# Selective state-space block with layer norms and block-quantised gated feed-forward

A Trainium2 kernel in raw Bass, and a series of changes to it. Each change is traced through the code, then its result is given.

The kernel works through eight tiles of 512 rows as a three-stage pipeline: each `step` runs the front of tile t, the back of tile t - 1 and the feed-forward of tile t - 2. `run` issues two steps, then a `Fori` loop with two steps per pass, then two more. Each of the five engines has its own program, and they are ordered only by semaphores wrapped in `Event`, where `at(item, n)` turns a tile index and a position inside the tile into a count. Matmuls and transposes write named PSUM banks, the scalar and vector engines read them out, and the gpsimd engine does masks, gating and the rescale of quantised blocks. The sync engine loads rows and weights and stores finished chunks out of the pair `xr[0]`, `xr[1]`.

## The inputs

The reference program's inputs, by name, type and shape:

~~~text
L0_attn_x: float32 [4, 1024, 256]
L0_attn_W_in: float32 [1024, 256]
L0_attn_conv_w: float32 [512, 1, 4]
L0_attn_conv_b: float32 [512]
L0_attn_W_x: float32 [32, 512]
L0_attn_W_dt: float32 [16, 512]
L0_attn_b_dt: float32 [16]
L0_attn_A_log: float32 [16]
L0_attn_D: float32 [512]
L0_attn_W_out: float32 [256, 512]
L0_ffn_w_gate: float32 [704, 256]
L0_ffn_w_up: float32 [704, 256]
L0_ffn_w_down: float32 [256, 704]
~~~

## The kernel

This version passes the check below. Parts that the changes do not touch are left out, as marked.

~~~python
from contextlib import ExitStack
import concourse.bass as bass
import concourse.mybir as mybir
import numpy as np
F32 = mybir.dt.float32
ACT = mybir.ActivationFunctionType
ALU = mybir.AluOpType
AX = mybir.AxisListType
P = 128
BATCH, SEQ, DM = 4, 1024, 256
DI = 512
NS = 16
TAPS = 4
FF = 704
BLK = 16
EPS = 1e-5
TILE = 512
NT = BATCH * SEQ // TILE
NC = TILE // P
KD = DM // P
ME = DI // P
SUB = 16
NSUB = P // SUB
FK = (FF + P - 1) // P
FLAST = FF - (FK - 1) * P
FPAD = FK * P
GW = [256, 256, FF - 512]
NG = len(GW)
QX = NC * DM
XB, HB = QX // BLK, FF // BLK
BCROWS = 80
BIG = float(2 ** 22)
LOW = 1.5 * BIG
TIE = 1.0 + 2.0 ** -22
CONSTS = {}
_at = 0
for _name, _n in (("ident", P), ("k_mask", P), ("q_mask", P), ("d_mask", P), ("g_lo", P), ("g_hi", P),
                  ("block", P), ("sel_lo", SUB), ("sel_hi", SUB), ("state_sel", NS), ("k_one", TILE), ("q_one", TILE)):
    CONSTS[_name] = (_at, _at + _n)
    _at += _n
NCONST = _at
PARAMS = {}
_at = 0
for _name, _n in (("conv_w", ME * TAPS), ("conv_b", ME), ("D", ME), ("A_log", 1), ("b_dt", 1)):
    PARAMS[_name] = (_at, _at + _n)
    _at += _n
NPARAM = _at
CONV_DONE = [2 * TAPS * (m // 2) + 2 * (TAPS - 1) + m % 2 + 1 for m in range(ME)]
class Event:
    def __init__(self, nc, ctx, name, per, setup=0):
        self.sem = ctx.enter_context(nc.semaphore(name))
        self.per = per
        self.setup = setup
    def at(self, item, n):
        return item * self.per + n + self.setup
def wait(engine, event, item, n):
    value = event.at(item, n)
    if not isinstance(value, int) or value > 0:
        engine.wait_ge(event.sem, value)
def build(nc, x, w_in_t, w_bc_t, w_out_t, w_gu, w_down, params, consts, out):
    x_v = x.rearrange("(t c p) d -> t p c d", c=NC, p=P)
    out_v = out.rearrange("(t c p) d -> t p c d", c=NC, p=P)
    ctx = ExitStack()
    with ctx:
        def sb(name, shape, dt=F32):
            return ctx.enter_context(nc.sbuf_tensor(name, shape, dt))
        def bank(name):
            return ctx.enter_context(nc.psum_tensor(name, [P, 512], F32))
        def event(name, per, setup=0):
            return Event(nc, ctx, name, per, setup)
        cst = sb("cst", [P, NCONST])
        prm = sb("prm", [P, NPARAM])
        carrier = sb("carrier", [P, 1])
        neg_a = sb("neg_a", [P, 1])
        win_t = sb("win_t", [P, KD, 2 * DI])
        wbc_t = sb("wbc_t", [P, ME, BCROWS])
        wout_t = sb("wout_t", [P, ME, DM])
        wgu_t = sb("wgu_t", [P, KD, NG, 512])
        wd_t = sb("wd_t", [P, FK, DM])
        def const(name):
            return cst[:, CONSTS[name][0]:CONSTS[name][1]]
        def param(name):
            return prm[:, PARAMS[name][0]:PARAMS[name][1]]
        ident = const("ident")
        xf = [sb(f"xf{j}", [P, NC, DM]) for j in range(2)]
        xr = [sb(f"xr{j}", [P, NC, DM]) for j in range(2)]
        xn_t = sb("xn_t", [P, KD, TILE])
        xi = sb("xi", [P, ME, TAPS - 1 + TILE])
        u = [sb(f"u{j}", [P, ME, TILE]) for j in range(2)]
        gz = [sb(f"gz{j}", [P, ME, TILE]) for j in range(2)]
# ... lines 91 to 104 left out
        q0s = sb("q0s", [NS, TILE])
        ones = sb("ones", [NS, P])
        kk = [sb(f"kk{j}", [P, TILE]) for j in range(2)]
        z_lo = [sb(f"z_lo{j}", [P, TILE]) for j in range(2)]
# ... lines 109 to 122 left out
        QSH = {"x": XB, "h": HB}
        qsrc = {q: sb(f"{q}q_src", [P, n, BLK]) for q, n in QSH.items()}
        qnrm = {q: sb(f"{q}q_nrm", [P, n, BLK]) for q, n in QSH.items()}
        qabs = {q: sb(f"{q}q_abs", [P, n, BLK]) for q, n in QSH.items()}
        qsum = {q: sb(f"{q}q_sum", [P, n, BLK]) for q, n in QSH.items()}
        qmax = {q: sb(f"{q}q_max", [P, n]) for q, n in QSH.items()}
        qneg = {q: sb(f"{q}q_neg", [P, n]) for q, n in QSH.items()}
# ... lines 130 to 137 left out
        ffn_b = [bank("ffn0"), bank("ffn1")]
        consts_in = event("consts_in", 16)
        wproj_in = event("wproj_in", 16)
        wx_in = event("wx_in", 16)
# ... lines 142 to 155 left out
        proj_read = event("proj_read", 2 * ME + 1)
        conv = event("conv", ME * TAPS + 1)
        u_ready = event("u_ready", ME)
        soft_act = event("soft_act", 4)
# ... lines 160 to 163 left out
        scans = event("scans", 5)
        factors = event("factors", 6)
        ut_ps = event("ut_ps", NC)
        ut_ready = event("ut_ready", NC)
# ... lines 168 to 179 left out
        q_max = {q: event(f"{q}q_max_e", 1) for q in "xh"}
        q_scale = {q: event(f"{q}q_scale_e", 3) for q in "xh"}
        q_norm = {q: event(f"{q}q_norm_e", 1) for q in "xh"}
        q_abs = {q: event(f"{q}q_abs_e", 1) for q in "xh"}
        q_round = {q: event(f"{q}q_round_e", 2) for q in "xh"}
        q_done = {q: event(f"{q}q_done_e", 1) for q in "xh"}
        WX, WH = 3, 2
        w_ps = event("w_ps", 1)
        w_ready = event("w_ready", 1)
        xq_ps = event("xq_ps", KD)
        xq_ready = event("xq_ready", KD)
        gu_ps = event("gu_ps", NG * NC)
        sg_ready = event("sg_ready", NG * NC)
        h_mul = event("h_mul", NG * NC)
        hq_ps = event("hq_ps", 2 * NC)
        hq_ready = event("hq_ready", 3 * NC)
        down_ps = event("down_ps", NC)
        out_ready = event("out_ready", NC, setup=1)
        w_gu_v = [w_gu[i].rearrange("p (b k) -> p b k", k=BLK) for i in range(WX)]
        w_down_v = [w_down[i].rearrange("p (b k) -> p b k", k=BLK) for i in range(WH)]
        block = ctx.enter_context(nc.Block())
        def run(engine, step):
            step(0, 0, True, False, False)
            step(0, 1, True, True, False)
            with engine.Fori(1, NT // 2) as p:
                step(p, 0, True, True, True)
                step(p, 1, True, True, True)
            step(NT // 2, 0, False, True, True)
            step(NT // 2, 1, False, False, True)
        @block.sync
        def _(sp):
            sp.dma_start(cst[:], consts).then_inc(consts_in.sem, 16)
            sp.dma_start(xf[0][:], x_v[0]).then_inc(xf_in[0].sem, 16)
            sp.dma_start(prm[:], params).then_inc(consts_in.sem, 16)
            sp.dma_start(win_t[:], w_in_t).then_inc(wproj_in.sem, 16)
            sp.dma_start(wbc_t[:], w_bc_t).then_inc(wproj_in.sem, 16)
# ... lines 216 to 218 left out
            def weights():
                for i in range(1, WX):
                    if i < WH:
                        wait(sp, q_norm["h"], i, 0)
                        sp.dma_start(qsrc["h"][:], w_down_v[i]).then_inc(wh_in.sem, 16)
                    wait(sp, w_ready, 4 * i - 2, 0)
                    sp.dma_start(qsrc["x"][:], w_gu_v[i]).then_inc(wx_in.sem, 16)
            def step(p, j, front, back, ffn, follows=True):
# ... lines 227 to 230 left out
                for c in range(NC):
                    if ffn:
                        wait(sp, out_ready, t - 2, c + 1)
                        sp.dma_start(out_v[t - 2][:, c, :], xr[j][:, c, :]).then_inc(out_sent[c].sem, 16)
                    if front:
# ... lines 236 to 238 left out
                    if c == 2 and front:
                        wait(sp, proj_read, t, 6)
                        wait(sp, factors, t - 1, 6)
                        wait(sp, masked, t - 1, 6)
                        for r in range(3):
# ... lines 244 to 260 left out
        def _(pe):
            pe.wait_ge(consts_in.sem, 32)
            def transpose_x(t, j, t0_free, t1_free):
                for k, free in ((0, t0_free), (1, t1_free)):
                    if k == 0:
                        wait(pe, normed[0], t, 1)
                    if free:
                        wait(pe, *free)
                    for c in range(NC):
                        last = pe.transpose(tr_b[k][:, c * P:(c + 1) * P], xf[j][:, c, k * P:(k + 1) * P], ident)
                    last.then_inc(xn_ps.sem, 1)
            def project(t, j, m, pos):
                b = proj_b[(pos + j) % 2]
                if pos == 0:
                    wait(pe, xn_ready, t, KD)
                wait(pe, proj_read, t, pos - 1)
                for k in range(KD):
                    last = pe.matmul(b[:], win_t[:, k, m * P:(m + 1) * P], xn_t[:, k, :],
                                     start=k == 0, stop=k == KD - 1)
                last.then_inc(proj_ps.sem, 1)
            def project_bc(t, j, pos):
                b = proj_b[(pos + j) % 2]
                wait(pe, proj_read, t, pos - 1)
                for m in range(ME):
                    wait(pe, u_ready, t, m + 1)
                    last = pe.matmul(b[0:BCROWS, :], wbc_t[:, m, :], u[j][:, m, :],
                                     start=m == 0, stop=m == ME - 1)
                last.then_inc(proj_ps.sem, 1)
            def chunk_transpose(t, j, c, free):
                wait(pe, *free)
                for m in range(ME):
                    last = pe.transpose(tr_b[0][:, m * P:(m + 1) * P], u[j][:, m, c * P:(c + 1) * P], ident)
                last.then_inc(ut_ps.sem, 1)
            def chunk_m(t, j, c, free):
                s = slice(c * P, (c + 1) * P)
                wait(pe, factors, t, 6)
                wait(pe, *free)
                pe.matmul(tr_b[1][:, 0:P + NS], kk[j][:, s], qq[j][:, c, :], start=True, stop=True)
                pe.matmul(tr_b[1][:, P + NS:P + NS + SUB], z_lo[j][:, s], const("sel_lo"), start=True, stop=False)
                pe.matmul(tr_b[1][:, P + NS:P + NS + SUB], z_hi[j][:, s], const("sel_hi"),
                          start=False, stop=True).then_inc(m_ps.sem, 1)
# ... lines 302 to 317 left out
            def chunk_state(t, c, free):
                wait(pe, *free)
                wait(pe, hs_ready, t, 2 * c + 2)
                for m in range(ME):
                    last = pe.transpose(tr_b[0][0:NS, m * P:(m + 1) * P], hs_t[:, m, :], ident)
                last.then_inc(hs_ps.sem, 1)
            def chunk_out(t, c, free):
                wait(pe, *free)
                wait(pe, yg_ready, t, c + 1)
                for m in range(ME):
                    last = pe.matmul(tr_b[1][:, 0:DM], yg[:, m, :], wout_t[:, m, :], start=m == 0, stop=m == ME - 1)
                last.then_inc(o_ps.sem, 1)
            def transpose_xq(t, t0_free, t1_free):
                src = qout["x"][:].rearrange("p b k -> p (b k)")
                for k, free in ((0, t0_free), (1, t1_free)):
                    if k == 0:
                        wait(pe, q_done["x"], t + WX, 1)
                    wait(pe, *free)
                    for c in range(NC):
                        last = pe.transpose(tr_b[k][:, c * P:(c + 1) * P],
                                            src[:, c * DM + k * P:c * DM + (k + 1) * P], ident)
                    last.then_inc(xq_ps.sem, 1)
            def gate_up(t, c):
                for g in range(NG):
                    if g == 0:
                        wait(pe, xq_ready, t, KD)
                    elif g == 1:
                        wait(pe, out_ready, t, c)
                    else:
                        wait(pe, h_mul, t, NG * c + 1)
                    for k in range(KD):
                        last = pe.matmul(ffn_b[g % 2][:, 0:2 * GW[g]], xq_t[:, k, c * P:(c + 1) * P],
                                         wgu_t[:, k, g, 0:2 * GW[g]], start=k == 0, stop=k == KD - 1)
                    last.then_inc(gu_ps.sem, 1)
            def hq_transposes(done, bank_a_free, bank_b_free, done_a, done_b):
                src = qout["h"][:].rearrange("p b k -> p (b k)")
                wait(pe, *done)
                wait(pe, *bank_a_free)
                for k in range(4):
                    last = pe.transpose(ffn_b[1][:, k * P:(k + 1) * P], src[:, k * P:(k + 1) * P], ident)
                last.then_inc(done_a, 1)
                wait(pe, *bank_b_free)
                pe.transpose(ffn_b[0][:, 0:P], src[:, 4 * P:5 * P], ident)
                pe.transpose(ffn_b[0][0:FLAST, P:2 * P], src[:, 5 * P:FF], ident).then_inc(done_b, 1)
            def down(t, c):
                hq_transposes((q_done["h"], WH + NC * t + c, 1), (h_mul, t, NG * c + 2), (h_mul, t, NG * c + 3),
                              hq_ps.sem, hq_ps.sem)
                wait(pe, hq_ready, t, 3 * c + 3)
                for k in range(FK):
                    n = P if k < FK - 1 else FLAST
                    last = pe.matmul(ffn_b[1][:, 0:DM], hq_t[0:n, k, :], wd_t[0:n, k, :],
                                     start=k == 0, stop=k == FK - 1)
                last.then_inc(down_ps.sem, 1)
            def weights():
                n = 0
                src = qout["x"][:].rearrange("p b k -> p (b k)")
                for i in range(WX):
                    wait(pe, q_done["x"], i, 1)
                    for half in range(2):
                        wait(pe, w_ready, n, 0)
                        for r in range(2):
                            for k in range(KD):
                                col = (2 * half + r) * DM + k * P
                                last = pe.transpose(ffn_b[n % 2][:, (KD * r + k) * P:(KD * r + k + 1) * P],
                                                    src[:, col:col + P], ident)
                        last.then_inc(w_ps.sem, 1)
                        n += 1
                    if i < WH:
                        hq_transposes((q_done["h"], i, 1), (w_ready, n, 0), (w_ready, n, 0), w_ps.sem, w_ps.sem)
                        n += 2
# ... lines 388 to 437 left out
        def _(act):
            def ln_root(n, t):
                wait(act, stats[n], t, 2)
                wait(act, newton[n], t, 0)
                act.activation(lnt[n][:, 0, :], lnm[n][:, :, 1], ACT.Ln, bias=EPS).then_inc(lnexp[n].sem, 1)
                wait(act, lnexp[n], t, 1)
                act.activation(lnt[n][:, 1, :], lnt[n][:, 0, :], ACT.Exp, scale=-0.5).then_inc(lnexp[n].sem, 1)
            def x_transposed(t):
                for k in range(KD):
                    wait(act, xn_ps, t, k + 1)
                    act.activation(xn_t[:, k, :], tr_b[k][:], ACT.Copy).then_inc(xn_ready.sem, 1)
            def read_xi(t, j, m):
                wait(act, proj_ps, t, m + 1)
                wait(act, conv, t, 0)
                act.activation(xi[:, m, TAPS - 1:], proj_b[(m + j) % 2][:], ACT.Copy).then_inc(proj_read.sem, 1)
            def read_z(t, j, m, pos):
                wait(act, proj_ps, t, pos + 1)
                wait(act, yg_ready, t - 2, NC)
                act.activation(gz[j][:, m - ME, :], proj_b[(pos + j) % 2][:], ACT.Silu).then_inc(proj_read.sem, 1)
            def read_bc(t, j, pos):
                wait(act, proj_ps, t, pos + 1)
                wait(act, rep_in, t, 0)
                act.activation(bcs[:], proj_b[(pos + j) % 2][0:BCROWS, :], ACT.Identity,
                               bias=param("b_dt")[0:BCROWS, :]).then_inc(proj_read.sem, 1)
            def silu_u(t, j, m):
                wait(act, conv, t, CONV_DONE[m])
                act.activation(u[j][:, m, :], u[j][:, m, :], ACT.Silu).then_inc(u_ready.sem, 1)
            def softplus(t):
# ... lines 466 to 476 left out
            def decay(t):
                wait(act, soft_dve, t, 3)
                wait(act, masked, t, 0)
                wait(act, scans, t, 0)
                act.activation(da[:, 0:TILE], expo[:], ACT.Exp, scale=neg_a[:, 0:1]).then_inc(da_ready.sem, 1)
            def chunk_copies(t, c):
                wait(act, ut_ps, t, c + 1)
                wait(act, y_ps, t, 2 * c)
                act.activation(u_t[:], tr_b[0][:], ACT.Copy).then_inc(ut_ready.sem, 1)
                wait(act, m_ps, t, c + 1)
                act.activation(m_t[:], tr_b[1][:, 0:P + NS], ACT.Copy).then_inc(m_base.sem, 1)
            def chunk_state(t, c):
                wait(act, hs_ps, t, c)
                for b in range(2):
                    wait(act, y_ps, t, 2 * c + b + 1)
                    src = y_b[b][:, 0:2 * (P + NS)].rearrange("p (m n) -> p m n", m=2)[:, :, P:P + NS]
                    act.activation(hs_t[:, 2 * b:2 * b + 2, :], src, ACT.Copy).then_inc(hs_ready.sem, 1)
            def xq_transposed(t):
                for k in range(KD):
                    wait(act, xq_ps, t, k + 1)
                    act.activation(xq_t[:, k, :], tr_b[k][:], ACT.Copy).then_inc(xq_ready.sem, 1)
            def gates(t, c):
                for g in range(NG):
                    wait(act, gu_ps, t, NG * c + g + 1)
                    act.activation(sg[:, 256 * g:256 * g + GW[g]], ffn_b[g % 2][:, 0:GW[g]],
                                   ACT.Silu).then_inc(sg_ready.sem, 1)
            def magnitude(q, n):
                wait(act, q_norm[q], n, 1)
                wait(act, q_round[q], n, 0)
                act.activation(qabs[q][:], qnrm[q][:], ACT.Abs, scale=BIG).then_inc(q_abs[q].sem, 1)
            def hq_copies(dst, w, a, b, ready):
                wait(act, *a)
                act.activation(dst[:, 0:4, w:w + P], ffn_b[1][:].rearrange("p (k n) -> p k n", k=4),
                               ACT.Copy).then_inc(ready, 1)
                wait(act, *b)
                act.activation(dst[:, 4, w:w + P], ffn_b[0][:, 0:P], ACT.Copy).then_inc(ready, 1)
                act.activation(dst[0:FLAST, 5, w:w + P], ffn_b[0][0:FLAST, P:2 * P], ACT.Copy).then_inc(ready, 1)
            def hq_transposed(t, c):
                hq_copies(hq_t, 0, (hq_ps, t, 2 * c + 1), (hq_ps, t, 2 * c + 2), hq_ready.sem)
            def weights():
                n = ready = 0
                for i in range(WX):
                    magnitude("x", i)
                    if i < WH:
                        magnitude("h", i)
                    for half in range(2):
                        wait(act, w_ps, n + 1, 0)
                        for r in range(2):
                            row = 4 * i + 2 * half + r
                            up, row = divmod(row, FK)
                            g = row // 2
                            w = min(P, GW[g] - (row % 2) * P)
                            o = up * GW[g] + (row % 2) * P
                            src = ffn_b[n % 2][:, KD * r * P:KD * (r + 1) * P].rearrange("p (k n) -> p k n", k=KD)
                            last = act.activation(wgu_t[:, :, g, o:o + w], src[:, :, 0:w], ACT.Copy)
                        last.then_inc(w_ready.sem, 1)
                        n += 1
                    if i < WH:
                        wait(act, w_ps, n + 1, 0)
                        act.activation(wd_t[:, 0:4, i * P:(i + 1) * P],
                                       ffn_b[1][:].rearrange("p (k n) -> p k n", k=4), ACT.Copy).then_inc(w_ready.sem, 1)
                        wait(act, w_ps, n + 2, 0)
                        act.activation(wd_t[:, 4, i * P:(i + 1) * P], ffn_b[0][:, 0:P], ACT.Copy)
                        act.activation(wd_t[0:FLAST, 5, i * P:(i + 1) * P], ffn_b[0][0:FLAST, P:2 * P],
                                       ACT.Copy).then_inc(w_ready.sem, 1)
                        n += 2
# ... lines 543 to 577 left out
                            read_z(t, j, m, m + 1)
                    if ffn:
                        magnitude("h", WH + NC * g + c)
                if front or back:
                    act.preload_act_table_set("natural_log_exp_and_others")
                if front:
                    softplus(t)
                if back:
                    ln_root(1, b)
                if front:
                    decay(t)
                if back:
                    magnitude("x", WX + b)
                if ffn:
                    hq_transposed(g, NC - 1)
                if not ffn and not back:
                    weights()
            act.wait_ge(consts_in.sem, 32)
            act.preload_act_table_set("natural_log_exp_and_others")
            act.activation(neg_a[:], param("A_log"), ACT.Exp).then_inc(nega_set.sem, 1)
            act.wait_ge(nega_set.sem, 1)
            act.activation(neg_a[:], neg_a[:], ACT.Copy, scale=-1.0).then_inc(nega_set.sem, 1)
            act.wait_ge(nega_set.sem, 2)
            run(act, step)
        @block.vector
        def _(dve):
            def ln_stats(n, t, src):
                for c in range(NC):
                    last = dve.bn_stats(lns[n][:, c, :], src[:, c, :])
                last.then_inc(stats[n].sem, 1)
                wait(dve, stats[n], t, 1)
                dve.memset(carrier[:], 0.0)
                for c in range(NC):
                    last = dve.bn_aggr(lnm[n][:, c, :], lns[n][:, c, :])
                last.then_inc(stats[n].sem, 1)
            def ln_apply(n, t, src, dst):
                r = lnt[n][:, 1, :]
                a, b2 = lnt[n][:, 2, :], lnt[n][:, 3, :]
                wait(dve, lnexp[n], t, 2)
                dve.scalar_tensor_tensor(a, lnm[n][:, :, 1], EPS, r, ALU.add, ALU.mult).then_inc(newton[n].sem, 1)
                wait(dve, newton[n], t, 1)
                dve.tensor_tensor(b2, a, r, ALU.mult).then_inc(newton[n].sem, 1)
                wait(dve, newton[n], t, 2)
                dve.tensor_scalar(a, b2, -0.5, 1.5, ALU.mult, ALU.add).then_inc(newton[n].sem, 1)
                wait(dve, newton[n], t, 3)
                dve.tensor_tensor(b2, a, r, ALU.mult).then_inc(newton[n].sem, 1)
                wait(dve, newton[n], t, 4)
                for c in range(NC):
                    last = dve.tensor_scalar(dst[:, c, :], src[:, c, :], lnm[n][:, c, 0:1], lnt[n][:, 3, c:c + 1],
                                             ALU.subtract, ALU.mult)
                last.then_inc(normed[n].sem, 1)
            def convolve(t, j, pair):
                for i in range(TAPS):
                    for n, m in enumerate(pair):
                        k = TAPS - 1 - i
                        w = param("conv_w")[:, m * TAPS + k:m * TAPS + k + 1]
                        src = xi[:, m, k:k + TILE]
                        if i == 0:
                            wait(dve, proj_read, t, m + 1)
                            if m == 0:
                                wait(dve, ut_ps, t - 2, NC)
                                wait(dve, conv, t - 1, ME * TAPS + 1)
                            dve.tensor_scalar(u[j][:, m, :], src, w, param("conv_b")[:, m:m + 1],
                                              ALU.mult, ALU.add).then_inc(conv.sem, 1)
                        else:
                            wait(dve, conv, t, 2 * TAPS * (m // 2) + 2 * (i - 1) + n + 1)
                            dve.scalar_tensor_tensor(u[j][:, m, :], src, w, u[j][:, m, :],
                                                     ALU.mult, ALU.add).then_inc(conv.sem, 1)
            def history(t, j):
                hist = xi[:, :, 0:TAPS - 1]
                wait(dve, conv, t, ME * TAPS)
                if j == 0:
                    dve.tensor_copy(hist, xi[:, :, TILE:TILE + TAPS - 1]).then_inc(conv.sem, 1)
                else:
                    dve.memset(hist, 0.0).then_inc(conv.sem, 1)
            def delta(t):
                wait(dve, soft_act, t, 4)
                dve.scalar_tensor_tensor(onep[:], onep[:], 1.0, expo[:], ALU.subtract,
                                         ALU.subtract).then_inc(soft_dve.sem, 1)
                dve.scalar_tensor_tensor(lnw[:], rep[:, 0, :], 0.0, lnw[:], ALU.max, ALU.add).then_inc(soft_dve.sem, 1)
                wait(dve, soft_dve, t, 2)
                dve.tensor_tensor(expo[:], lnw[:], onep[:], ALU.subtract).then_inc(soft_dve.sem, 1)
                wait(dve, soft_dve, t, 3)
                wait(dve, factors, t, 0)
                dve.tensor_tensor(db[:], expo[:], rep[:, 1, :], ALU.mult).then_inc(db_ready.sem, 1)
            def decay_factors(t, j):
                rev = slice(None, None, -1)
                cc = rep[:, 2, :]
                wait(dve, da_ready, t, 1)
                wait(dve, factors, t, 0)
                wait(dve, y_ps, t - 2, 2 * NC)
                for c in range(NC):
                    last = dve.tensor_tensor_scan(q0s[:, c * P:(c + 1) * P], da[0:NS, c * P:(c + 1) * P], ones[:],
                                                  1.0, ALU.mult, ALU.mult)
                last.then_inc(scans.sem, 1)
                wait(dve, masked, t, 1)
                dve.tensor_tensor_scan(kk[j][:, rev], da_k[:, rev], const("k_one")[:, rev], 0.0,
                                       ALU.mult, ALU.add).then_inc(scans.sem, 1)
                wait(dve, masked, t, 2)
                dve.tensor_tensor_scan(qs[:], da_q[:], const("q_one"), 0.0, ALU.mult, ALU.add).then_inc(scans.sem, 1)
                wait(dve, masked, t, 5)
                dve.tensor_tensor_scan(z_lo[j][:, rev], da_d[:, rev], c_lo[:, rev], 0.0,
                                       ALU.mult, ALU.add).then_inc(scans.sem, 1)
                wait(dve, masked, t, 6)
                dve.tensor_tensor_scan(z_hi[j][:, rev], da_d[:, rev], c_hi[:, rev], 0.0,
                                       ALU.mult, ALU.add).then_inc(scans.sem, 1)
                wait(dve, scans, t, 1)
                dve.tensor_tensor(q0[j][:], q0s[:], cc[0:NS, :], ALU.mult).then_inc(factors.sem, 1)
                dve.tensor_copy(dend[j][:], q0s[:].rearrange("n (c p) -> n c p", p=P)[:, :, P - 1]).then_inc(factors.sem, 1)
                wait(dve, scans, t, 2)
                wait(dve, db_ready, t, 1)
                dve.tensor_tensor(kk[j][:], kk[j][:], db[:], ALU.mult).then_inc(factors.sem, 1)
                wait(dve, scans, t, 3)
                dve.tensor_tensor(qq[j][:, :, 0:P], qs[:].rearrange("n (c p) -> n c p", p=P),
                                  c_q[:].rearrange("n (c p) -> n c p", p=P), ALU.mult).then_inc(factors.sem, 1)
                wait(dve, scans, t, 4)
                dve.tensor_tensor(z_lo[j][:], z_lo[j][:], db[:], ALU.mult).then_inc(factors.sem, 1)
                wait(dve, scans, t, 5)
                dve.tensor_tensor(z_hi[j][:], z_hi[j][:], db[:], ALU.mult).then_inc(factors.sem, 1)
            def chunk_m(t, c):
                wait(dve, m_base, t, c + 1)
                within = tr_b[1][:, P + NS:P + NS + SUB].unsqueeze(1).broadcast_to([P, NSUB, SUB])
                dve.tensor_tensor(m_in[:].rearrange("p (i s) -> p i s", i=NSUB), within,
                                  const("block").rearrange("p (i s) -> p i s", i=NSUB), ALU.mult).then_inc(m_within.sem, 1)
                wait(dve, m_within, t, c + 1)
                dve.tensor_tensor(m_t[:, 0:P], m_t[:, 0:P], m_in[:], ALU.add).then_inc(m_ready.sem, 1)
            def chunk_y(t, j, c):
                wait(dve, hs_ready, t, 2 * c + 2)
                wait(dve, yg_ready, t, c)
                for m in range(ME):
                    o = (m % 2) * (P + NS)
                    last = dve.scalar_tensor_tensor(yd[:, m, :], u[j][:, m, c * P:(c + 1) * P], param("D")[:, m:m + 1],
                                                    y_b[m // 2][:, o:o + P], ALU.mult, ALU.add)
                last.then_inc(yd_ready.sem, 1)
            def chunk_state(t, j, c):
                wait(dve, hs_ps, t, c + 1)
                if j == 0 and c == 0:
                    dve.tensor_copy(h[:], tr_b[0][0:NS, :]).then_inc(h_ready.sem, 1)
                else:
                    wait(dve, h_ready, t, c)
                    dve.scalar_tensor_tensor(h[:], h[:], dend[j][:, c:c + 1], tr_b[0][0:NS, :],
                                             ALU.mult, ALU.add).then_inc(h_ready.sem, 1)
            def residual(t, j, c, item):
                wait(dve, o_ps, t, c + 1)
                wait(dve, xr_in[j][c], item, 16)
                dve.tensor_tensor(xr[j][:, c, :], xr[j][:, c, :], tr_b[1][:, 0:DM], ALU.add).then_inc(x1_ready.sem, 1)
            def scale(q, n):
                dve.tensor_reduce(qmax[q][:], qsrc[q][:], AX.X, ALU.max,
                                  apply_absolute_value=True).then_inc(q_max[q].sem, 1)
                wait(dve, q_max[q], n, 1)
                dve.tensor_scalar(qinv[q][:], qmax[q][:], TIE / 6.0, TIE * 1e-12, ALU.mult, ALU.max).then_inc(q_scale[q].sem, 1)
                wait(dve, q_done[q], n, 0)
                dve.tensor_scalar(qneg[q][:], qmax[q][:], -1.0 / 6.0, -1e-12, ALU.mult, ALU.min).then_inc(q_scale[q].sem, 1)
                wait(dve, q_scale[q], n, 1)
                dve.reciprocal(qinv[q][:], qinv[q][:]).then_inc(q_scale[q].sem, 1)
            def rounding(q, n):
                wait(dve, q_abs[q], n, 1)
                wait(dve, q_done[q], n, 0)
                dve.scalar_tensor_tensor(qsum[q][:], qabs[q][:], LOW, qnrm[q][:], ALU.max,
                                         ALU.add).then_inc(q_round[q].sem, 1)
                wait(dve, q_round[q], n, 1)
                dve.scalar_tensor_tensor(qsum[q][:], qabs[q][:], LOW, qsum[q][:], ALU.max,
                                         ALU.subtract).then_inc(q_round[q].sem, 1)
            def normalise(q, n):
                wait(dve, q_scale[q], n, 3)
                wait(dve, q_round[q], n, 0)
                wait(dve, q_abs[q], n, 0)
                dve.tensor_tensor(qnrm[q][:], qsrc[q][:], qinv[q][:].unsqueeze(2).broadcast_to([P, QSH[q], BLK]),
                                  ALU.mult).then_inc(q_norm[q].sem, 1)
            def gated(t, c):
                for g in range(NG):
                    wait(dve, sg_ready, t, NG * c + g + 1)
                    if g == 0:
                        wait(dve, q_norm["h"], WH + NC * t + c, 0)
                    cols = slice(256 * g, 256 * g + GW[g])
                    dve.tensor_tensor(qsrc["h"][:].rearrange("p b k -> p (b k)")[:, cols], sg[:, cols],
                                      ffn_b[g % 2][:, GW[g]:2 * GW[g]], ALU.mult).then_inc(h_mul.sem, 1)
            def final(t, j, c):
                wait(dve, down_ps, t, c + 1)
                dve.tensor_tensor(xr[j][:, c, :], xr[j][:, c, :], ffn_b[1][:, 0:DM], ALU.add).then_inc(out_ready.sem, 1)
            def weights():
                for i in range(WX):
                    wait(dve, wx_in, i, 16)
                    scale("x", i)
                    normalise("x", i)
                    if i < WH:
                        wait(dve, wh_in, i, 16)
                        scale("h", i)
                    rounding("x", i)
                    if i < WH:
                        rounding("h", i)
# ... lines 769 to 804 left out
                    delta(t)
                if back:
                    wait(dve, xq_ready, b, 0)
                    dst = qsrc["x"][:].rearrange("p b k -> p (b k)").rearrange("p (c d) -> p c d", c=NC)
                    ln_apply(1, b, xr[1 - j], dst)
                    wait(dve, normed[1], b, 1)
                    scale("x", WX + b)
                    normalise("x", WX + b)
                if front:
                    decay_factors(t, j)
                if back:
                    rounding("x", WX + b)
                if ffn:
                    final(g, j, NC - 1)
                if not ffn and not back:
                    weights()
            dve.memset(da[:, TILE:TILE + 1], 0.0)
            dve.memset(ones[:], 1.0).then_inc(out_ready.sem, 1)
            dve.memset(xi[:, :, 0:TAPS - 1], 0.0).then_inc(const_set.sem, 1)
            dve.wait_ge(consts_in.sem, 32)
            for j in range(2):
                dve.tensor_copy(qq[j][:, :, P:P + NS], const("state_sel").unsqueeze(1).broadcast_to([P, NC, NS])).then_inc(const_set.sem, 1)
            dve.wait_ge(const_set.sem, 3)
            run(dve, step)
        @block.gpsimd
        def _(pool):
            def by_chunk(ap):
                return ap.rearrange("n (c p) -> n c p", p=P)
            def masks(t):
                def put(dst, src, mask):
                    m = const(mask).unsqueeze(1).broadcast_to([P, NC, P])
                    pool.tensor_tensor(by_chunk(dst[:]), by_chunk(src), m, ALU.mult).then_inc(masked.sem, 1)
                wait(pool, factors, t, 0)
                wait(pool, scans, t, 0)
                wait(pool, da_ready, t, 1)
                put(da_k, da[:, 1:TILE + 1], "k_mask")
                put(da_q, da[:, 0:TILE], "q_mask")
                put(c_q, rep[:, 2, :], "q_mask")
                put(da_d, da[:, 1:TILE + 1], "d_mask")
                put(c_lo, rep[:, 2, :], "g_lo")
                put(c_hi, rep[:, 2, :], "g_hi")
            def gate(t, j, c):
                wait(pool, yd_ready, t, c + 1)
                wait(pool, o_ps, t, c)
                pool.tensor_tensor(yg[:], yd[:], gz[j][:, :, c * P:(c + 1) * P], ALU.mult).then_inc(yg_ready.sem, 1)
            def normalise(q, n):
                wait(pool, q_scale[q], n, 3)
                wait(pool, q_round[q], n, 0)
                wait(pool, q_abs[q], n, 0)
                pool.tensor_tensor(qnrm[q][:], qsrc[q][:], qinv[q][:].unsqueeze(2).broadcast_to([P, QSH[q], BLK]),
                                   ALU.mult).then_inc(q_norm[q].sem, 1)
            def rescale(q, n, *free):
                wait(pool, q_round[q], n, 2)
                if free:
                    wait(pool, *free)
                pool.tensor_tensor(qout[q][:], qsum[q][:], qneg[q][:].unsqueeze(2).broadcast_to([P, QSH[q], BLK]),
                                   ALU.mult).then_inc(q_done[q].sem, 1)
            def step(p, j, front, back, ffn):
                t = 2 * p + j
                b, g = t - 1, t - 2
                for c in range(NC):
                    if back:
                        gate(b, 1 - j, c)
                    if ffn:
                        n = WH + NC * g + c
                        normalise("h", n)
                        rescale("h", n)
                if front:
                    masks(t)
                if back:
                    rescale("x", WX + b)
                if not ffn and not back:
                    for i in range(WX):
                        if i < WH:
                            normalise("h", i)
                        rescale("x", i)
                        if i < WH:
                            if i:
                                wait(pool, w_ps, 4 * i, 0)
                            rescale("h", i)
            pool.wait_ge(consts_in.sem, 32)
            run(pool, step)
def layout(a):
    f = np.float32
    def k_tiles(w):
        n, k = w.shape
        return np.ascontiguousarray(w.T.reshape(k // P, P, n).transpose(1, 0, 2))
    w_bc = np.zeros((BCROWS, DI), f)
    w_bc[0:NS] = a["L0_attn_W_dt"]
# ... lines 894 to 899 left out
    def put(name, value):
        params[:value.shape[0], PARAMS[name][0]:PARAMS[name][1]] = value
    put("conv_w", a["L0_attn_conv_w"].reshape(ME, P, TAPS).transpose(1, 0, 2).reshape(P, ME * TAPS))
    put("conv_b", a["L0_attn_conv_b"].reshape(ME, P).T)
    put("D", a["L0_attn_D"].reshape(ME, P).T)
    put("A_log", np.tile(a["L0_attn_A_log"], NSUB)[:, None])
    put("b_dt", a["L0_attn_b_dt"][:, None])
    return {
        "x": a["L0_attn_x"].reshape(BATCH * SEQ, DM), "w_in_t": k_tiles(a["L0_attn_W_in"]), "w_bc_t": k_tiles(w_bc),
        "w_out_t": k_tiles(a["L0_attn_W_out"]), "w_gu": np.ascontiguousarray(w_gu),
        "w_down": a["L0_ffn_w_down"].reshape(DM // P, P, FF), "params": params,
    }
def masks():
    f = np.float32
    i, n = np.divmod(np.arange(P), NS)
    i, n = i[:, None], n[:, None]
    s = np.arange(P)[None, :]
    split = np.where(i == 0, P, SUB * i)
    c = np.zeros((P, NCONST), f)
    def put(name, value):
        c[:, CONSTS[name][0]:CONSTS[name][1]] = value
    put("ident", np.eye(P, dtype=f))
    put("k_mask", s < split - 1)
    put("k_one", np.tile(s == split - 1, NC))
    put("q_mask", (s // SUB == i) & (i > 0))
    put("q_one", np.tile((s == SUB * i - 1) & (i > 0), NC))
    put("d_mask", np.broadcast_to(s % SUB != SUB - 1, (P, P)))
    put("g_lo", s % SUB == i)
    put("g_hi", s % SUB == i + NSUB)
    put("sel_lo", s[:, :SUB] == i)
    put("sel_hi", s[:, :SUB] == i + NSUB)
    put("state_sel", (s[:, :NS] == n) & (i == 0))
    put("block", np.arange(P)[:, None] // SUB == s // SUB)
    return c
_INS = ["x", "w_in_t", "w_bc_t", "w_out_t", "w_gu", "w_down", "params", "consts"]
def kernel(**inputs):
# ... lines 936 to 941 left out
    for name in _INS:
        a = np.ascontiguousarray(arrays[name])
        given[f"in_{name}"] = a
        args.append(nc.dram_tensor(f"in_{name}", a.shape, mybir.dt.from_np(a.dtype), kind="ExternalInput").ap())
    out = nc.dram_tensor("out", (BATCH * SEQ, DM), F32, kind="ExternalOutput").ap()
    build(nc, *args, out)
    r = run_bass_kernel_spmd(nc, [given], core_ids=[0])
    return r.results[0]["out"].reshape(BATCH, SEQ, DM)
~~~

## The check

Each version is built for the chip and then run in the instruction-level simulator with its race detector on. The run must end, and the outputs must be finite and agree with the reference within bounds. A version can fail by a data race (a PSUM bank conflict among them), a semaphore race, a deadlock, NaN or inf, wrong values, a read of memory that it has not written, or a refusal by the build. The simulator fills memory that was never written with NaN and refuses most reads of bytes that still belong to an earlier tile.

## Change 1, to the kernel above

~~~diff
--- before.py
+++ after.py
@@ -47,12 +47,11 @@
 NPARAM = _at
 CONV_DONE = [2 * TAPS * (m // 2) + 2 * (TAPS - 1) + m % 2 + 1 for m in range(ME)]
 class Event:
-    def __init__(self, nc, ctx, name, per, setup=0):
+    def __init__(self, nc, ctx, name, per):
         self.sem = ctx.enter_context(nc.semaphore(name))
         self.per = per
-        self.setup = setup
     def at(self, item, n):
-        return item * self.per + n + self.setup
+        return item * self.per + n
 def wait(engine, event, item, n):
     value = event.at(item, n)
     if not isinstance(value, int) or value > 0:
@@ -66,8 +65,8 @@
             return ctx.enter_context(nc.sbuf_tensor(name, shape, dt))
         def bank(name):
             return ctx.enter_context(nc.psum_tensor(name, [P, 512], F32))
-        def event(name, per, setup=0):
-            return Event(nc, ctx, name, per, setup)
+        def event(name, per):
+            return Event(nc, ctx, name, per)
         cst = sb("cst", [P, NCONST])
         prm = sb("prm", [P, NPARAM])
         carrier = sb("carrier", [P, 1])
@@ -194,7 +193,7 @@
         hq_ps = event("hq_ps", 2 * NC)
         hq_ready = event("hq_ready", 3 * NC)
         down_ps = event("down_ps", NC)
-        out_ready = event("out_ready", NC, setup=1)
+        out_ready = event("out_ready", NC)
         w_gu_v = [w_gu[i].rearrange("p (b k) -> p b k", k=BLK) for i in range(WX)]
         w_down_v = [w_down[i].rearrange("p (b k) -> p b k", k=BLK) for i in range(WH)]
         block = ctx.enter_context(nc.Block())
@@ -341,6 +340,7 @@
                 for g in range(NG):
                     if g == 0:
                         wait(pe, xq_ready, t, KD)
+                        wait(pe, hq_ready, t, 3 * c)
                     elif g == 1:
                         wait(pe, out_ready, t, c)
                     else:
@@ -733,10 +733,10 @@
             def rounding(q, n):
                 wait(dve, q_abs[q], n, 1)
                 wait(dve, q_done[q], n, 0)
-                dve.scalar_tensor_tensor(qsum[q][:], qabs[q][:], LOW, qnrm[q][:], ALU.max,
+                dve.scalar_tensor_tensor(qsum[q][:], qabs[q][:], BIG, qnrm[q][:], ALU.max,
                                          ALU.add).then_inc(q_round[q].sem, 1)
                 wait(dve, q_round[q], n, 1)
-                dve.scalar_tensor_tensor(qsum[q][:], qabs[q][:], LOW, qsum[q][:], ALU.max,
+                dve.scalar_tensor_tensor(qsum[q][:], qabs[q][:], BIG, qsum[q][:], ALU.max,
                                          ALU.subtract).then_inc(q_round[q].sem, 1)
             def normalise(q, n):
                 wait(dve, q_scale[q], n, 3)
~~~

The change removes the setup offset from Event and out_ready, adds a wait on hq_ready in gate_up, and puts BIG for LOW in rounding. Two things are to be checked: whether each wait on out_ready passes only after the final it names, counting every increment of that semaphore, and whether the sum of max(qabs, BIG) and qnrm rounds on the intended grid for both signs.

`out_ready` has per `NC` = 4, so `at(item, n)` is now 4·item + n. Two places raise it: `final`, once per chunk, and `dve.memset(ones[:], 1.0).then_inc(out_ready.sem, 1)`, which stays and runs before `run(dve, step)`. For chunk 0 of tile 0, `wait(sp, out_ready, t - 2, c + 1)` asks for 1. The memset alone supplies that, so every wait for 1 or more passes one `final` too early.

The sync engine therefore treats `xr[0][:, 0, :]` as finished before `final` has touched it. It stores the chunk and gives the space up to tile 2's rows, whose arrival `residual` awaits through `xr_in[j][c]`. Tile 0's second layer norm still needs `xr[0]`. Its `bn_stats` calls stand behind tile 0's own load and residual, and nothing orders them against the second load. That load and that read race.

In `rounding`, a negative `qnrm` added to 2^22 falls below 2^22, where fp32 steps are 0.25 instead of 0.5. This second fault would show only in compared values, and the race on `xr[0]` is met before any comparison.

Verdict: it fails with a data race.

Result: the version failed with a data race.

~~~text
RaceCondition: Single-core race (core 0)
READ(xr0) without proper synchronization with prior op WRITE(xr0) that updates xr_in00 to 32, but this READ only waited on xr_in00 >= 16. The prior op is SDMA packets on HWDGE queue of SP (qSPDynamicHW) engines 0,1,2,3,4,5,6,7,8,9,10,11,12,13,14,15 (#71 on engine 0).
Prior Instruction I-171 :  SP DMACopy out=[dt.float32@xr0_set:[[1024, 128], [1, 256]], R64[SP_bcreg0_lo:SP_bcreg0_hi]] in=[dt.float32@in_x_set:R[SP_tmp_169][[256, 128], [1, 256]], R64[SP_bcreg0_lo:SP_bcreg0_hi]] queue=qSPDynamicHW mode=Copy oob_is_err=True cce_op=AluOpType.bypass single_packet=False ant_dge_precooked=True  update:S[xr_in00]+=16
Current Instruction I-3205 : DVE BNStats wait:S[x1_ready]>=4 out=[dt.float32@lns1_set:[[24, 128], [1, 6]]] in=[dt.float32@xr0_set:[[1024, 128], [1, 256]]] 
~~~

## Change 2, to the kernel above

~~~diff
--- before.py
+++ after.py
@@ -30,7 +30,6 @@
 XB, HB = QX // BLK, FF // BLK
 BCROWS = 80
 BIG = float(2 ** 22)
-LOW = 1.5 * BIG
 TIE = 1.0 + 2.0 ** -22
 CONSTS = {}
 _at = 0
@@ -47,12 +46,11 @@
 NPARAM = _at
 CONV_DONE = [2 * TAPS * (m // 2) + 2 * (TAPS - 1) + m % 2 + 1 for m in range(ME)]
 class Event:
-    def __init__(self, nc, ctx, name, per, setup=0):
+    def __init__(self, nc, ctx, name, per):
         self.sem = ctx.enter_context(nc.semaphore(name))
         self.per = per
-        self.setup = setup
     def at(self, item, n):
-        return item * self.per + n + self.setup
+        return item * self.per + n
 def wait(engine, event, item, n):
     value = event.at(item, n)
     if not isinstance(value, int) or value > 0:
@@ -66,8 +64,8 @@
             return ctx.enter_context(nc.sbuf_tensor(name, shape, dt))
         def bank(name):
             return ctx.enter_context(nc.psum_tensor(name, [P, 512], F32))
-        def event(name, per, setup=0):
-            return Event(nc, ctx, name, per, setup)
+        def event(name, per):
+            return Event(nc, ctx, name, per)
         cst = sb("cst", [P, NCONST])
         prm = sb("prm", [P, NPARAM])
         carrier = sb("carrier", [P, 1])
@@ -194,7 +192,7 @@
         hq_ps = event("hq_ps", 2 * NC)
         hq_ready = event("hq_ready", 3 * NC)
         down_ps = event("down_ps", NC)
-        out_ready = event("out_ready", NC, setup=1)
+        out_ready = event("out_ready", NC)
         w_gu_v = [w_gu[i].rearrange("p (b k) -> p b k", k=BLK) for i in range(WX)]
         w_down_v = [w_down[i].rearrange("p (b k) -> p b k", k=BLK) for i in range(WH)]
         block = ctx.enter_context(nc.Block())
@@ -341,6 +339,7 @@
                 for g in range(NG):
                     if g == 0:
                         wait(pe, xq_ready, t, KD)
+                        wait(pe, hq_ready, t, 3 * c)
                     elif g == 1:
                         wait(pe, out_ready, t, c)
                     else:
@@ -512,6 +511,7 @@
                 act.activation(dst[:, 4, w:w + P], ffn_b[0][:, 0:P], ACT.Copy).then_inc(ready, 1)
                 act.activation(dst[0:FLAST, 5, w:w + P], ffn_b[0][0:FLAST, P:2 * P], ACT.Copy).then_inc(ready, 1)
             def hq_transposed(t, c):
+                wait(act, down_ps, t, c)
                 hq_copies(hq_t, 0, (hq_ps, t, 2 * c + 1), (hq_ps, t, 2 * c + 2), hq_ready.sem)
             def weights():
                 n = ready = 0
@@ -733,10 +733,10 @@
             def rounding(q, n):
                 wait(dve, q_abs[q], n, 1)
                 wait(dve, q_done[q], n, 0)
-                dve.scalar_tensor_tensor(qsum[q][:], qabs[q][:], LOW, qnrm[q][:], ALU.max,
+                dve.scalar_tensor_tensor(qsum[q][:], qabs[q][:], BIG, qnrm[q][:], ALU.max,
                                          ALU.add).then_inc(q_round[q].sem, 1)
                 wait(dve, q_round[q], n, 1)
-                dve.scalar_tensor_tensor(qsum[q][:], qabs[q][:], LOW, qsum[q][:], ALU.max,
+                dve.scalar_tensor_tensor(qsum[q][:], qabs[q][:], BIG, qsum[q][:], ALU.max,
                                          ALU.subtract).then_inc(q_round[q].sem, 1)
             def normalise(q, n):
                 wait(dve, q_scale[q], n, 3)
@@ -819,7 +819,7 @@
                 if not ffn and not back:
                     weights()
             dve.memset(da[:, TILE:TILE + 1], 0.0)
-            dve.memset(ones[:], 1.0).then_inc(out_ready.sem, 1)
+            dve.memset(ones[:], 1.0)
             dve.memset(xi[:, :, 0:TAPS - 1], 0.0).then_inc(const_set.sem, 1)
             dve.wait_ge(consts_in.sem, 32)
             for j in range(2):
@@ -868,6 +868,7 @@
                     if ffn:
                         n = WH + NC * g + c
                         normalise("h", n)
+                        wait(pool, hq_ps, g, 2 * c)
                         rescale("h", n)
                 if front:
                     masks(t)
~~~

The change drops out_ready's setup count with its memset increment, adds waits in gate_up, hq_transposed and the gpsimd step, and replaces LOW by BIG in rounding. Two things are to be checked: whether the added waits on hq_ready, down_ps and hq_ps can always be met without a cycle, and whether max(qabs, BIG) plus qnrm lands on the intended rounding grid for either sign.

Each `down` call raises `hq_ps` twice and then `down_ps` once. `hq_transposed(t, c)` asks `down_ps` for 4t + c, yet it already asks `hq_ps` for 8t + 2c + 1, the first increment after 4t + c complete calls. Matmuls complete in program order, so the old wait implies the new one. `hq_ready` at 12t + 3c is what `down(t, c - 1)` itself waited for. The gpsimd wait for 8g + 2c concerns transposes of earlier chunks only, fed by earlier rescales. No cycle arises, and the setup count and its increment leave together.

`magnitude` makes `qabs` = |`qnrm`|·2^22, so every |`qnrm`| below 1 takes the floor. With 1.5·2^22, sums of either sign stay in [2^22, 2^23), where fp32 steps are 0.5. With `BIG`, a negative `qnrm` takes the sum below 2^22, where the step is 0.25: +0.3 becomes 0.5, but -0.3 becomes -0.25.

Negative values of magnitude below 1 thus land on quarters. Both weight matrices and both activations pass through `rounding`, so the feed-forward output departs from the reference.

Verdict: it gives wrong values.

Result: the version gave wrong values.

~~~text
output 0 (4, 1024, 256): relative error 5.563e-02 (under 2e-2 is asked for); farthest at (0, 502, 254): 2.8160181045532227 for 2.2043561935424805
~~~

## Change 3, to the kernel above

~~~diff
--- before.py
+++ after.py
@@ -664,7 +664,6 @@
                 rev = slice(None, None, -1)
                 cc = rep[:, 2, :]
                 wait(dve, da_ready, t, 1)
-                wait(dve, factors, t, 0)
                 wait(dve, y_ps, t - 2, 2 * NC)
                 for c in range(NC):
                     last = dve.tensor_tensor_scan(q0s[:, c * P:(c + 1) * P], da[0:NS, c * P:(c + 1) * P], ones[:],
~~~

The change removes from decay_factors the vector engine's wait on factors for the preceding tiles. Two things are to be checked: whether the scans overwrite q0s and qs only after the previous tile's reads of them are complete, and whether the wait on factors in delta precedes decay_factors on the vector engine in every step that runs it.

`q0s` is read by the product into `q0[j]` and the copy into `dend[j]`, and `qs` by the product into `qq[j]`. All three run on the vector engine and raise `factors`, as increments 1, 2 and 4 of the six per tile. The scans of tile t must therefore follow count 6t - 2, which 6t covers. Inside `decay_factors` no wait on `factors` is left; its first scan waits on `da_ready` and `y_ps`, which count other things.

`delta(t)` holds `wait(dve, factors, t, 0)`, which is 6t, just before its product into `db`. It also precedes `decay_factors(t, j)` necessarily: the scans wait for `da_ready` of tile t, raised by `decay(t)`, which waits for `soft_dve` at 3t + 3, raised by the third operation of `delta(t)`. No step can reach the scans without `delta` of the same tile.

The Trainium skill's PSUM page states that the VectorE queue is strict FIFO. A wait passed in `delta` therefore covers every later vector instruction, the scans included, and `factors` only grows. The deleted wait repeated a condition already established; for tile 0 its value was 0 and it was never issued.

Verdict: it passes the check.

Result: the version passed the check.

## Change 4, to the kernel above

~~~diff
--- before.py
+++ after.py
@@ -47,12 +47,11 @@
 NPARAM = _at
 CONV_DONE = [2 * TAPS * (m // 2) + 2 * (TAPS - 1) + m % 2 + 1 for m in range(ME)]
 class Event:
-    def __init__(self, nc, ctx, name, per, setup=0):
+    def __init__(self, nc, ctx, name, per):
         self.sem = ctx.enter_context(nc.semaphore(name))
         self.per = per
-        self.setup = setup
     def at(self, item, n):
-        return item * self.per + n + self.setup
+        return item * self.per + n
 def wait(engine, event, item, n):
     value = event.at(item, n)
     if not isinstance(value, int) or value > 0:
@@ -66,8 +65,8 @@
             return ctx.enter_context(nc.sbuf_tensor(name, shape, dt))
         def bank(name):
             return ctx.enter_context(nc.psum_tensor(name, [P, 512], F32))
-        def event(name, per, setup=0):
-            return Event(nc, ctx, name, per, setup)
+        def event(name, per):
+            return Event(nc, ctx, name, per)
         cst = sb("cst", [P, NCONST])
         prm = sb("prm", [P, NPARAM])
         carrier = sb("carrier", [P, 1])
@@ -194,7 +193,7 @@
         hq_ps = event("hq_ps", 2 * NC)
         hq_ready = event("hq_ready", 3 * NC)
         down_ps = event("down_ps", NC)
-        out_ready = event("out_ready", NC, setup=1)
+        out_ready = event("out_ready", NC)
         w_gu_v = [w_gu[i].rearrange("p (b k) -> p b k", k=BLK) for i in range(WX)]
         w_down_v = [w_down[i].rearrange("p (b k) -> p b k", k=BLK) for i in range(WH)]
         block = ctx.enter_context(nc.Block())
@@ -512,6 +511,7 @@
                 act.activation(dst[:, 4, w:w + P], ffn_b[0][:, 0:P], ACT.Copy).then_inc(ready, 1)
                 act.activation(dst[0:FLAST, 5, w:w + P], ffn_b[0][0:FLAST, P:2 * P], ACT.Copy).then_inc(ready, 1)
             def hq_transposed(t, c):
+                wait(act, down_ps, t, c)
                 hq_copies(hq_t, 0, (hq_ps, t, 2 * c + 1), (hq_ps, t, 2 * c + 2), hq_ready.sem)
             def weights():
                 n = ready = 0
@@ -819,7 +819,7 @@
                 if not ffn and not back:
                     weights()
             dve.memset(da[:, TILE:TILE + 1], 0.0)
-            dve.memset(ones[:], 1.0).then_inc(out_ready.sem, 1)
+            dve.memset(ones[:], 1.0)
             dve.memset(xi[:, :, 0:TAPS - 1], 0.0).then_inc(const_set.sem, 1)
             dve.wait_ge(consts_in.sem, 32)
             for j in range(2):
@@ -868,6 +868,7 @@
                     if ffn:
                         n = WH + NC * g + c
                         normalise("h", n)
+                        wait(pool, hq_ps, g, 2 * c)
                         rescale("h", n)
                 if front:
                     masks(t)
~~~

The change removes out_ready's setup offset and the ones memset's increment of it, and adds a wait on down_ps in hq_transposed and one on hq_ps before the gpsimd rescale. Two things are to be checked: whether every wait on out_ready still matches the final it stands for, and whether the added waits on down_ps and hq_ps can always be met without a cycle between engines.

`final` is now the only instruction that raises `out_ready`, four times per tile in chunk order. The sync wait for tile t - 2 asks for 4(t - 2) + c + 1, the count once `final` of chunk c is done. `gate_up` asks for 4t + c, every `final` before chunk c, and 0 for the first chunk. The offset of 1 and the increment that paid for it leave together. `ones` stays ordered, since later vector instructions raise `const_set` to the awaited 3.

Each `down` call raises `hq_ps` twice, then `down_ps` once. `hq_transposed(t, c)` already waits for `hq_ps` at 8t + 2c + 1, the first increment after 4t + c whole calls. The Trainium skill's TensorE page has matmuls complete in program order, so `down_ps` has reached 4t + c by then.

The gpsimd wait asks `hq_ps` for 8g + 2c, the transposes of earlier chunks. `normalise("h", n)` just before it needs the scale of chunk c, made from `gated` and `gate_up` of that chunk. That `gate_up` waited for `final` of chunk c - 1, which follows `down` of chunk c - 1. Both added waits are already implied.

Verdict: it passes the check.

Result: the version passed the check.

## Change 5, to the kernel above

~~~diff
--- before.py
+++ after.py
@@ -819,7 +819,7 @@
                 if not ffn and not back:
                     weights()
             dve.memset(da[:, TILE:TILE + 1], 0.0)
-            dve.memset(ones[:], 1.0).then_inc(out_ready.sem, 1)
+            dve.memset(ones[:], 1.0)
             dve.memset(xi[:, :, 0:TAPS - 1], 0.0).then_inc(const_set.sem, 1)
             dve.wait_ge(consts_in.sem, 32)
             for j in range(2):
~~~

The change removes the increment of out_ready from the memset of ones and leaves the declaration of out_ready as it is. Two things are to be checked: whether the memset of ones is ordered before the scans in decay_factors that read it, and whether the increments of out_ready reach each value that at() computes in time for the waits in gate_up and the sync step.

`dve.memset(ones[:], 1.0)` is followed on the same in-order queue by the memset of `xi` and two copies, which bring `const_set` to 3. `dve.wait_ge(const_set.sem, 3)` stands before `run(dve, step)`, so the scans in `decay_factors` still find `ones` written.

`out_ready` keeps `setup=1`, so `at(item, n)` is 4·item + n + 1, while its only remaining source is `final`. At the first feed-forward chunk, `gate_up` with g = 1 calls `wait(pe, out_ready, t, c)` with t = 0 and c = 0: it asks for 1, and the count is 0.

The first increment must come from `final` of that chunk, which waits for `down_ps` at 1. That needs `down(0, 0)`, whose transposes wait for `h_mul` at 2 and 3. The second product in `gated` waits for `sg_ready` at 2. `gates` raises that only once `gu_ps` is 2, and `gu_ps` stands at 1 because its next increment belongs to the g = 1 matmul that is parked. Tensor, scalar and vector engines wait on one another in a closed circle.

Verdict: it deadlocks.

Result: the version deadlocked.

~~~text
DeadlockException: Deadlock detected!
simulate(): machine quiescent with 15 timeline(s) still parked — deadlock:
  Core 0: ACT waits for PE, PE waits for DVE, DVE waits for ACT.
  The program has branches, so an instruction said to be still to come may never run.
  Core 0: ACT is stuck at I-2146 (Activation, kernel.py:501): gu_ps (Sem172) is 1 and must be >= 2. PE I-788 (Matmult, kernel.py:349) adds 1 on each pass of its loop, and PE is stuck in that loop at I-792; 47 more instructions would add to it.
  Core 0: PE is stuck at I-792 (Matmult, kernel.py:349): out_ready (Sem178) is 0 and must be >= 1. DVE I-3443 (TensorTensor, kernel.py:757) would add 1, but comes 45 instructions after I-3340, where DVE is stuck; 15 more instructions would add to it.
[cut]
~~~

## Change 6, on top of change 4

~~~diff
--- before.py
+++ after.py
@@ -30,7 +30,6 @@
 XB, HB = QX // BLK, FF // BLK
 BCROWS = 80
 BIG = float(2 ** 22)
-LOW = 1.5 * BIG
 TIE = 1.0 + 2.0 ** -22
 CONSTS = {}
 _at = 0
@@ -340,6 +339,7 @@
                 for g in range(NG):
                     if g == 0:
                         wait(pe, xq_ready, t, KD)
+                        wait(pe, hq_ready, t, 3 * c)
                     elif g == 1:
                         wait(pe, out_ready, t, c)
                     else:
@@ -645,7 +645,6 @@
                                                      ALU.mult, ALU.add).then_inc(conv.sem, 1)
             def history(t, j):
                 hist = xi[:, :, 0:TAPS - 1]
-                wait(dve, conv, t, ME * TAPS)
                 if j == 0:
                     dve.tensor_copy(hist, xi[:, :, TILE:TILE + TAPS - 1]).then_inc(conv.sem, 1)
                 else:
@@ -733,10 +732,10 @@
             def rounding(q, n):
                 wait(dve, q_abs[q], n, 1)
                 wait(dve, q_done[q], n, 0)
-                dve.scalar_tensor_tensor(qsum[q][:], qabs[q][:], LOW, qnrm[q][:], ALU.max,
+                dve.scalar_tensor_tensor(qsum[q][:], qabs[q][:], BIG, qnrm[q][:], ALU.max,
                                          ALU.add).then_inc(q_round[q].sem, 1)
                 wait(dve, q_round[q], n, 1)
-                dve.scalar_tensor_tensor(qsum[q][:], qabs[q][:], LOW, qsum[q][:], ALU.max,
+                dve.scalar_tensor_tensor(qsum[q][:], qabs[q][:], BIG, qsum[q][:], ALU.max,
                                          ALU.subtract).then_inc(q_round[q].sem, 1)
             def normalise(q, n):
                 wait(dve, q_scale[q], n, 3)
~~~

The change replaces LOW by BIG in rounding, adds a wait on hq_ready in gate_up, and removes the wait on conv in history. Two things are to be checked: whether history writes the first columns of xi only after convolve's reads of them, and whether max(qabs, BIG) plus qnrm rounds on the intended grid for positive and negative values.

In `convolve` the last tap of each m has k = 0 and reads `xi[:, m, 0:512]`, while `history` writes columns 0 to 2 of all four m. `conv` rises 16 times per tile before `history`. The last instruction, m = 3 with i = 3, waits for 8 + 4 + 1 + 1 = 14 within the tile. Increments 15 and 16 belong to the k = 0 reads of m = 2 and m = 3.

The deleted `wait(dve, conv, t, ME * TAPS)` asked for 16 and was the only wait in `history`. The `tensor_copy` into `hist` now overwrites columns of `xi` whose last two readers are unconfirmed, a data race in the first tile. The Trainium skill's VectorE page draws an operation's last input as consumed before the drain that holds the next, yet calls that drain a start-to-start gap and adds that a next operation that is not held starts earlier, so the drain does not stand in for the deleted wait.

In `rounding`, `BIG` plus a negative `qnrm` drops below 2^22, where steps are 0.25 instead of 0.5. That second fault shows only when outputs are compared, after `history` has already raced.

Verdict: it fails with a data race.

Result: the version failed with a data race.

~~~text
RaceCondition: Single-core race (core 0)
WRITE(xi) without proper synchronization with prior op READ(xi) which is DVE instruction #37, but this WRITE is only synchronized with DVE instructions through #36.
Prior Instruction I-2993 : DVE TensorScalarPtr wait:S[conv]>=13 out=[dt.float32@u0_set+1024:[[2048, 128], [1, 512]]] in=[dt.float32@xi_set+1030:[[2060, 128], [1, 512]], dt.float32@prm_set+8:[[26, 128], [1, 1]], dt.float32@u0_set+1024:[[2048, 128], [1, 512]]] op0=AluOpType.mult reverse0=False op1=AluOpType.add reverse1=False apply_transpose=False is_tensor_scalar_addr=False is_scalar_tensor_tensor=True is_tensor_tensor_scan=False negate_second_output=False  update:S[conv]++1
[cut]
~~~
